# A change to a kernel

A Trainium2 kernel in raw Bass. Each change is traced through the code before it is run; then its result is given, and at the end why.

## The inputs

From the reference program:

~~~python
kernel_name = 'mk_flamingo_gated_d1_seqx_r4_573a83'
~~~

The reference program's inputs, by name, type and shape:

~~~text
x: float32 [16, 128, 256]
ctx_1024: float32 [16, 128, 256]
g_xattn: float32 [1]
g_ffn: float32 [1]
L0_xattn_Wq: float32 [256, 256]
L0_xattn_bq: float32 [256]
L0_xattn_Wk: float32 [256, 256]
L0_xattn_bk: float32 [256]
L0_xattn_Wv: float32 [256, 256]
L0_xattn_bv: float32 [256]
L0_xattn_Wo: float32 [256, 256]
L0_xattn_bo: float32 [256]
L0_ffn_Wg: float32 [256, 16]
L0_ffn_W1: float32 [16, 256, 512]
L0_ffn_b1: float32 [16, 512]
L0_ffn_W11: float32 [16, 256, 512]
L0_ffn_b11: float32 [16, 512]
L0_ffn_W2: float32 [16, 512, 256]
L0_ffn_b2: float32 [16, 256]
L0_ffn_Ws1: float32 [256, 1024]
L0_ffn_bs1: float32 [1024]
L0_ffn_Ws11: float32 [256, 1024]
L0_ffn_bs11: float32 [1024]
L0_ffn_Ws2: float32 [1024, 256]
L0_ffn_bs2: float32 [256]
~~~

## The kernel

This version passes the check below. Parts that the changes do not touch are left out, as marked.

~~~python
from contextlib import ExitStack
import concourse.bass as bass
from concourse import mybir
P = 128
F32 = mybir.dt.float32
F32R = mybir.dt.float32r
I32 = mybir.dt.int32
U32 = mybir.dt.uint32
ALU = mybir.AluOpType
ACT = mybir.ActivationFunctionType
AX = mybir.AxisListType
TILES = 16
D = 256
# ... lines 14 to 21 left out
E = 16
HID = 512
HC = HID // P
# ... lines 25 to 29 left out
PAIRS = TILES // 2
UNITS = 4
TOKENS = TILES * P
TOPK = 2
BLOCKS = (TOPK * TOKENS + E * (P - 1)) // P
ROWS = BLOCKS * P
XBUFS = 4
AHEAD = 6
LOOPED = (BLOCKS - 1 - AHEAD) // 4 * 4
ITEMS = E + 2
USLOTS = 2
WSLOTS = 3
UCOLS = 2 * DC * HID
DCOLS = HC * D
# ... lines 44 to 46 left out
GROUP = 4
PIECES = 2 * (PAIRS - 4)
GATHERS = 8
NEXT_PIECES = 4
PAD = TILES // 2
# ... lines 52 to 55 left out
C_ID, C_TRI, C_ONE, C_HM = 0, P, 2 * P, 3 * P
# ... lines 57 to 59 left out
CONSTS = C_IT + TILES
B_Q, B_K, B_V, B_S1, B_S11 = 0, DC, 2 * DC, 3 * DC, 3 * DC + SC
BIASES = 3 * DC + 2 * SC
def flamingo_layer(nc, x, ctx_t, attn_w, col_bias, bo, g_xattn, g_ffn, w_gate, up_w, down_w, expert_bias,
                   bs2, consts, out):
    es = ExitStack()
    with es:
        def sb(name, shape, dt=F32):
            return es.enter_context(nc.sbuf_tensor(name, shape, dt))
        def sem(name):
            return es.enter_context(nc.semaphore(name))
        sorted_x = nc.dram_tensor("sorted_x", (ROWS, D), F32, kind="Internal").ap()
        sorted_y = nc.dram_tensor("sorted_y", (ROWS, D), F32, kind="Internal").ap()
        big = es.enter_context(nc.psum_tensor("big", [P, 2, 2, 512], F32))
        mid = es.enter_context(nc.psum_tensor("mid", [P, 2, 512], F32))
        work = es.enter_context(nc.psum_tensor("work", [P, 512], F32))
        last = es.enter_context(nc.psum_tensor("last", [P, 512], F32))
        zbank = (last, work)
        const = sb("const", [P, CONSTS])
        ident = const[:, C_ID:C_ID + P]
        bias = sb("bias", [P, BIASES])
# ... lines 81 to 89 left out
        dring = sb("dring", [P, WSLOTS, DCOLS])
        bring = sb("bring", [P, WSLOTS, BCOLS])
        xsT_hi = sb("xsT_hi", [P, 2, D], F32R)
        xsT_lo = sb("xsT_lo", [P, 2, D], F32R)
# ... lines 94 to 97 left out
        chosen = sb("chosen", [P, TOPK, TILES, E])
        top2 = sb("top2", [P, TOPK, TILES])
        cnt = sb("cnt", [P, 2, E])
        oh = sb("oh", [P, PAD + TILES, E])
        run = sb("run", [P, 2, PAD + TILES, E])
        pre = sb("pre", [P, 2, E // 2 + E])
        pos_f = sb("pos_f", [P, TOPK, TILES])
        pos = sb("pos", [P, TOPK, TILES], U32)
        gate = sb("gate", [P, TOPK, TILES])
        gtmp = sb("gtmp", [P, 3, TILES])
        blk_f = sb("blk_f", [P, BLOCKS])
# ... lines 109 to 115 stand in the diff
            assert taken[0] <= ARENA, taken[0]
            return arena[:, taken[0] - cols:taken[0]]
        kblk = part(2 * RH * CTX).rearrange("p (s h k) -> p s h k", s=2, h=RH)
# ... lines 119 to 121 left out
        vpad = part(2 * UNITS * HG * CW).rearrange("p (s u h c) -> p s u h c", s=2, u=UNITS, h=HG)
# ... lines 123 to 132 left out
        gshT = part(2 * HC * 512).rearrange("p (s c n) -> p s c n", s=2, c=HC)
# ... lines 134 to 140 left out
        gg = part(2 * HID).rearrange("p (s n) -> p s n", s=2)
        gT = part(2 * HID).rearrange("p (s c n) -> p s c n", s=2, c=HC)
        xs = part(XBUFS * D).rearrange("p (s n) -> p s n", s=XBUFS)
        ysb = part(2 * D).rearrange("p (s n) -> p s n", s=2)
        raw = part(2 * UCOLS).rearrange("p (s n) -> p s n", s=2)
        gs_hi = u_hi[:, 0, 0:2 * 512].rearrange("p (s n) -> p s n", s=2)
        gs_lo = u_lo[:, 0, 0:2 * 512].rearrange("p (s n) -> p s n", s=2)
        d_hi, d_lo = u_hi[:, 0, 2 * 512:UCOLS], u_lo[:, 0, 2 * 512:UCOLS]
        wr_hi, wr_lo = [u[:, 1, 0:WR].rearrange("p (w c n) -> p w c n", w=3, c=DC) for u in (u_hi, u_lo)]
        ctx_hi, ctx_lo = [u[:, 1, WR:UCOLS].rearrange("p (c n) -> p c n", c=DC) for u in (u_hi, u_lo)]
# ... lines 151 to 156 stand in the diff
        xfs = sb("xfs", [P, 2, D])
        xfT = sb("xfT", [P, DC, 2 * P])
        wg_pad = sb("wg_pad", [P, DC, P])
# ... lines 160 to 177 left out
        gT_ready = sem("gT_ready")
# ... lines 179 to 190 left out
        xsT_ready = sem("xsT_ready")
# ... lines 192 to 212 left out
        d_hi_done = sem("d_hi_done")
        d_split = sem("d_split")
        gs_hi_ready = sem("gs_hi_ready")
        gs_lo_ready = sem("gs_lo_ready")
        gs_used = sem("gs_used")
        split_done = sem("split_done")
        xfT_hi_kept = sem("xfT_hi_kept")
        rows_hi = sem("rows_hi")
# ... lines 221 to 227 left out
        dve_step = sem("dve_step")
# ... lines 229 to 248 left out
        pt_ready = sem("pt_ready")
# ... lines 250 to 257 left out
        lg_taken = sem("lg_taken")
# ... lines 259 to 261 left out
        rank_ps = sem("rank_ps")
        totals_ps = sem("totals_ps")
        rank_taken = sem("rank_taken")
# ... lines 265 to 269 left out
        w_even = sem("w_even")
# ... lines 271 to 281 left out
        g_ready = sem("g_ready")
        gt_ps = sem("gt_ps")
        down_ps = sem("down_ps")
        y_ready = sem("y_ready")
# ... lines 286 to 289 left out
        gsh_ready = sem("gsh_ready")
        z_ps = sem("z_ps")
        z_taken = sem("z_taken")
# ... lines 293 to 299 left out
        combined = sem("combined")
        gates_ready = sem("gates_ready")
        stored = sem("stored")
# ... lines 303 to 309 stand in the diff
        LAST = PAIRS - 1
        @block.sync
        def _(sp):
            sp.dma_start(x_all[:, 0, :], x[:, 0, :]).then_inc(x_first_loaded, 16)
            sp.dma_start(const[:, C_ID:C_ID + P], consts[:, C_ID:C_ID + P]).then_inc(ident_loaded, 16)
            sp.dma_start(wqkvo[:, 1], attn_w[:, 1]).then_inc(k_w_loaded, 16)
            sp.dma_start(bias[:, :], col_bias).then_inc(bias_loaded, 16)
            sp.dma_start(wqkvo[:, 2], attn_w[:, 2]).then_inc(v_w_loaded, 16)
            sp.dma_start(const[:, C_ID + P:CONSTS], consts[:, C_ID + P:CONSTS]).then_inc(const_loaded, 16)
# ... lines 319 to 324 left out
            sp.dma_start(wg_pad[:, :, 0:E], w_gate).then_inc(wg_loaded, 16)
            def load_raw(i):
                sp.dma_start(raw[:, i % 2, :], up_w[i]).then_inc(raw_odd if i % 2 else raw_even, 16)
            def load_down(i):
                done = w_odd if i % 2 else w_even
                sp.dma_start(dring[:, i % WSLOTS, :], down_w[i]).then_inc(done, 16)
                if 0 < i <= E:
                    sp.dma_start(bring[:, i % WSLOTS, :], expert_bias[i - 1].partition_broadcast(P)).then_inc(done, 16)
            sp.wait_ge(exps_done, 1)
            sp.wait_ge(xs_zero, 1)
            for r in range(0, BLOCKS, ZROWS):
                n = min(ZROWS, BLOCKS - r)
                sp.dma_start(sorted_x[r * P:(r + n) * P, :].rearrange("(p t) n -> p t n", p=P),
                             dring[:, :, :].rearrange("p s (t n) -> p (s t) n", n=D)[:, 0:n, :]).then_inc(zeroed, 16)
# ... lines 339 to 342 left out
            sp.dma_start(bs2_bc[:, :], bs2.partition_broadcast(P)).then_inc(w_even, 16)
# ... lines 344 to 349 left out
            sp.wait_ge(split_done, 1)
# ... lines 351 to 355 left out
            sp.wait_ge(split_done, 2)
            sp.wait_ge(scattered, 16 * TOPK * GROUP)
            load_down(1)
            sp.wait_ge(w_even, 32)
            sp.wait_ge(scattered, 16 * TOPK * 2 * GROUP)
            load_down(2)
            sp.wait_ge(scattered, 16 * TILES * TOPK)
            for b in range(XBUFS):
                sp.dma_start(xs[:, b, :], sorted_x[b * P:(b + 1) * P, :]).then_inc(xs_loaded[b], 16)
            sp.wait_ge(table_ready, 1)
            for i in range(3, ITEMS):
                sp.wait_ge(split_done, i - 1)
                load_raw(i)
                sp.wait_ge(w_odd if i % 2 else w_even, 32 * (i // 2))
                if i == 3:
                    sp.wait_ge(z_ps, TILES)
# ... lines 372 to 380 left out
        def _(pe):
            mm, tr = nc.tensor.matmul, nc.tensor.transpose
# ... lines 383 to 396 left out
            def project_rounded(w, hi, lo, done):
                for m in range(DC):
                    for c in range(DC):
                        bank = work[:, m * 2 * P:(m + 1) * 2 * P]
                        w_hi, w_lo = wr_hi[:, w, c, m * P:(m + 1) * P], wr_lo[:, w, c, m * P:(m + 1) * P]
# ... lines 402 to 552 left out
            def shared_up(s, c, halves=range(2)):
                h, g = divmod(s, TILES // GROUP)
                n = HC * s + c
                if n >= 2 and 0 in halves:
                    pe.wait_ge(gsh_ready, n - 1)
                slot = (ITEMS - 1) % USLOTS if h else 0
                x_hi = [xfT_hi[:, k, GROUP * P * g:GROUP * P * (g + 1)] for k in range(DC)]
                x_lo = [xfT_lo[:, k, GROUP * P * g:GROUP * P * (g + 1)] for k in range(DC)]
                for w in halves:
                    for k in range(DC):
                        o = (w * DC + k) * HID + c * P
                        w_hi, w_lo = u_hi[:, slot, o:o + P], u_lo[:, slot, o:o + P]
                        mm(big[:, c % 2, w, :], w_hi, x_hi[k], start=(k == 0), stop=False)
                        mm(big[:, c % 2, w, :], w_hi, x_lo[k], start=False, stop=False)
# ... lines 567 to 587 stand in the diff
            pe.wait_ge(split_done, 1)
            pe.wait_ge(xfT_kept, 2)
            shared_up(0, 0)
            shared_up(0, 1, [0])
            pe.wait_ge(o_taken, 2 * LAST + 2)
            transpose_xf(LAST)
            shared_up(0, 1, [1])
# ... lines 595 to 623 stand in the diff
                slot = pe.snap(item % USLOTS)
                pe.wait_ge(split_done, pe.snap(item + 1))
                pe.wait_ge(w_even, pe.snap(32 * (item // 2) + 32))
                pe.wait_ge(w_odd, pe.snap(32 * ((item + 1) // 2)))
                pe.wait_ge(xsT_ready, b + 1)
# ... lines 629 to 638 left out
            def transpose_hidden(b, p):
                pe.wait_ge(g_ready, b + 1)
                if not (isinstance(b, int) and b < 1):
                    pe.wait_ge(gT_ready, b)
                for c in range(HC):
                    i = tr(mid[:, 0, c * P:(c + 1) * P], gg[:, p, c * P:(c + 1) * P], ident)
                i.then_inc(gt_ps, 1)
            def down(b, p):
                slot = pe.snap(item_of(b) % WSLOTS)
                pe.wait_ge(gT_ready, b + 1)
                if not (isinstance(b, int) and b < 1):
                    pe.wait_ge(y_ready, b)
                for c in range(HC):
                    i = mm(mid[:, 1, 0:D], gT[:, p, c, :], dring[:, slot, c * D:(c + 1) * D], start=(c == 0), stop=(c == HC - 1))
# ... lines 653 to 659 stand in the diff
                    up(n + 1, 1 - p)
                if rows:
# ... lines 662 to 674 stand in the diff
            transpose_hidden(0, 0)
            for n in range(1, 5):
# ... lines 677 to 680 left out
            for n in range(LOOPED + 1, BLOCKS - 1):
                slot(n, n % XBUFS, n + 3 < BLOCKS, True)
            pe.wait_ge(h_taken, BLOCKS)
            pe.wait_ge(split_done, ITEMS)
            shared_up(4, 0)
            transpose_hidden(BLOCKS - 1, (BLOCKS - 1) % 2)
# ... lines 687 to 718 stand in the diff
            act.dma_start(ctxT, ctx_t[0]).then_inc(ctx_loaded, 16)
            act.dma_start(wqkvo[:, 0], attn_w[:, 0]).then_inc(q_w_loaded, 16)
# ... lines 721 to 723 left out
            def exps(j, u):
                n = 4 * j + u
                act.wait_ge(negmax_ready, n + 1)
                if not (isinstance(n, int) and n < 2):
                    act.wait_ge(pt_ready, 2 * n - 2)
# ... lines 729 to 732 left out
            def copy_probs(j, u):
# ... lines 734 to 736 left out
                for g in range(1 if isinstance(j, int) and j == LAST and u > 0 else 2):
                    act.wait_ge(pt_ready, 2 * n + g + 1)
# ... lines 739 to 745 left out
            def round_xfT(j):
                act.wait_ge(xfT_ready, j + 1)
                nc.scalar.activation(xfT_hi[:, :, bass.ds(2 * P * j, 2 * P)], xfT[:, :, :], ACT.Copy).then_inc(xfT_hi_kept, 1)
# ... lines 749 to 794 left out
            for n in range(NEXT_PIECES):
                part = slice(n * UCOLS // NEXT_PIECES, (n + 1) * UCOLS // NEXT_PIECES)
                nc.scalar.activation(u_hi[:, 1, part], raw_first[:, part], ACT.Copy).then_inc(next_hi, 1)
            def shared_silu(s, c):
                n = HC * s + c
                o = B_S1 + HC * (s // (TILES // GROUP)) + c
                act.wait_ge(sh_ps, n + 1)
                if n >= 2:
# ... lines 803 to 817 stand in the diff
            def copy_hidden(b, p):
                act.wait_ge(gt_ps, b + 1)
                if not (isinstance(b, int) and b < 2):
                    act.wait_ge(down_ps, b - 1)
                nc.scalar.activation(gT[:, p, :, :].rearrange("p c n -> p (c n)"), mid[:, 0, :], ACT.Copy).then_inc(gT_ready, 1)
            def load_rows(b, q):
                act.wait_ge(xs_ps, b - XBUFS + 1)
                act.dma_start(xs[:, q, :], sorted_x[bass.ds(b * P, P), :]).then_inc(xs_loaded[q], 16)
            def store_rows(b, p):
                act.wait_ge(y_ready, b + 1)
# ... lines 828 to 845 left out
            with act.Fori(1, LOOPED // 4) as i:
                for q in range(1, 5):
# ... lines 848 to 864 stand in the diff
                act.dma_start(out[:, t, :], x_all[:, t, :]).then_inc(stored, 16)
            act.wait_ge(stored, 16 * TILES)
        @block.vector
        def _(dve):
# ... lines 869 to 871 left out
            def link(ins):
                links[0] += 1
                ins.then_inc(dve_step, 1)
                dve.wait_ge(dve_step, base[0] + links[0])
            def carry():
                v.memset(carrier[:, :], 0.0)
            def norm_var(src, mv, ve, nm, b, done):
# ... lines 879 to 884 left out
                v.tensor_scalar(ve[:, b:b + 1], mv[:, b, 1:2], EPS, None, ALU.add).then_inc(done, 1)
# ... lines 886 to 889 left out
            def ln1_apply(j, b):
# ... lines 891 to 893 left out
                v.tensor_scalar(xn[:, b, :], x_all[:, 2 * j + b, :], mv1[:, b, 0:1], rs1[:, b:b + 1],
                                ALU.subtract, ALU.mult).then_inc(xn_ready, 1)
            def add_attention(j, b, bank=work):
# ... lines 897 to 899 left out
                v.scalar_tensor_tensor(out=x_all[:, n, :], in0=bank[:, 0:D], scalar=tanh_g[:, 0:1], in1=x_all[:, n, :],
                                       op0=ALU.mult, op1=ALU.add).then_inc(o_taken, 1)
# ... lines 902 to 907 left out
            def ln2_apply(j, b):
# ... lines 909 to 912 left out
                v.tensor_scalar(xfs[:, b, :], x_all[:, n, :], mv2[:, b, 0:1], rs2[:, b:b + 1],
                                ALU.subtract, ALU.mult).then_inc(xf_ready, 1)
# ... lines 915 to 981 left out
            def choose(j):
# ... lines 983 to 986 left out
                for b in range(2):
                    ins = v.max(top8[:, b, :], logits[:, b, :])
                link(ins)
                carry()
                for b in range(2):
                    ins = v.max_index(idx8[:, b, :], top8[:, b, :], logits[:, b, :])
# ... lines 993 to 1009 left out
            def count_last():
                marks(EARLY, TILES)
                for t in range(EARLY, TILES):
                    ins = v.tensor_tensor(run[:, 0, PAD + t, :], run[:, 0, PAD + t - 1, :], oh[:, PAD + t, :], ALU.add)
# ... lines 1014 to 1081 left out
            v.memset(oh[:, 0:PAD, :], 0.0).then_inc(warm_zero, 1)
# ... lines 1083 to 1116 left out
                for q in range(2):
                    pair(2 * i + q, q, True, True, True)
            assert links[0] - before == LINKS, links[0] - before
# ... lines 1120 to 1141 stand in the diff
                    n = GROUP * s + t
                    tile = GROUP * g + t
# ... lines 1144 to 1150 stand in the diff
            for b in range(2):
                add_attention(LAST, b, last if b else work)
                ln2_stats(LAST, b)
# ... lines 1154 to 1158 left out
            shared_hidden(0, [0])
            copy_xfT(LAST)
            count_early()
            shared_hidden(0, [1])
            choose_copy(LAST)
            choose(LAST)
# ... lines 1165 to 1177 stand in the diff
            while step < E:
                link(v.tensor_tensor(pre[:, 1 - cur, AT:], pre[:, cur, AT:], pre[:, cur, AT - step:AT + E - step], ALU.add))
# ... lines 1180 to 1186 stand in the diff
            prod = rt[:, 1:1 + TOPK, :].rearrange("p k (t e) -> p k t e", t=TILES)
# ... lines 1188 to 1195 stand in the diff
            link(v.tensor_reduce(blk_f[:, :], blk_cmp[:, :, :], AX.X, ALU.add))
            v.tensor_scalar(blk_item[:, :], blk_f[:, :], float(E - 1), 1.0, ALU.min, ALU.add).then_inc(table_ready, 1)
            def next_lo(n):
                part = slice(n * UCOLS // NEXT_PIECES, (n + 1) * UCOLS // NEXT_PIECES)
# ... lines 1200 to 1218 stand in the diff
            link(v.tensor_scalar(gate[:, 0, :], gtmp[:, 0, :], tanh_g[:, 1:2], None, ALU.mult))
            v.tensor_tensor(gate[:, 1, :], gate[:, 0, :], gtmp[:, 1, :], ALU.mult).then_inc(gates_ready, 1)
            def slot_of(b):
                item = dve.value_load(blk_item[0:1, bass.ds(b, 1)], min_val=1, max_val=E)
                return dve.snap(item % WSLOTS)
            def add_biases(b, p):
                slot = slot_of(b)
                dve.wait_ge(up_ps, b + 1)
                if not (isinstance(b, int) and b < 2):
                    dve.wait_ge(s_ready, b - 1)
                    dve.wait_ge(g_ready, b - 1)
                v.tensor_tensor(hb1[:, p, :], big[:, p, 0, :], bring[:, slot, 0:HID], ALU.add).then_inc(h1_ready, 1)
                v.tensor_tensor(hb11[:, p, :], big[:, p, 1, :], bring[:, slot, HID:2 * HID], ALU.add).then_inc(h_taken, 1)
            def hidden(b, p):
# ... lines 1233 to 1236 left out
                v.tensor_tensor(gg[:, p, :], last[:, :], hb11[:, p, :], ALU.mult).then_inc(g_ready, 1)
            def add_out_bias(b, p):
# ... lines 1239 to 1242 left out
                v.tensor_tensor(ysb[:, p, :], mid[:, 1, 0:D], bring[:, slot, 2 * HID:BCOLS], ALU.add).then_inc(y_ready, 1)
            dve.wait_ge(table_ready, 1)
            def slot(n, q, rows, ahead):
# ... lines 1246 to 1248 left out
                if rows:
                    copy_rows(n + 3, 1 - p)
                if ahead:
# ... lines 1252 to 1258 stand in the diff
            copy_rows(3, 1)
            hidden(1, 1)
            for n in range(1, 5):
                slot(n, n % XBUFS, True, True)
            with dve.Fori(1, LOOPED // 4) as i:
                for q in range(1, 5):
# ... lines 1265 to 1277 stand in the diff
                dve.wait_ge(gathered[t // GROUP], 32 * GROUP)
                link(v.scalar_tensor_tensor(out=x_all[:, t, :], in0=yg[:, n, 0, :], scalar=gate[:, 0, t:t + 1], in1=x_all[:, t, :],
                                            op0=ALU.mult, op1=ALU.add))
                v.scalar_tensor_tensor(out=x_all[:, t, :], in0=yg[:, n, 1, :], scalar=gate[:, 1, t:t + 1], in1=x_all[:, t, :],
# ... lines 1282 to 1288 stand in the diff
                if n == 13:
# ... lines 1290 to 1303 stand in the diff
                    add_shared(3 + h)
            add_shared(7)
        @block.gpsimd
        def _(pool):
            g = nc.gpsimd
            def rstd1(j, tiles=slice(0, 2)):
                early = isinstance(j, int) and j < 2
                pool.wait_ge(ln1_var, 2 * j + tiles.stop)
# ... lines 1312 to 1320 left out
            def rstd2(j, tiles=slice(0, 2)):
                late = isinstance(j, int) and j >= LAST - 1
                pool.wait_ge(ln2_var, 2 * j + tiles.stop)
# ... lines 1324 to 1343 left out
            def bias_x(j):
                pool.wait_ge(xn_ready, 2 * j + 2)
                rows = x_all[:, bass.ds(2 * j, 2), :]
                g.tensor_tensor(rows, rows, bo_g.unsqueeze(1).to_broadcast([P, 2, D]), ALU.add).then_inc(x_biased, 1)
            def normalise(j, u):
# ... lines 1349 to 1351 left out
                g.tensor_tensor(probs[:, u % 2, 0:heads, :], probs[:, u % 2, 0:heads, :],
                                rinv[:, u % 2, 0:heads].unsqueeze(2).to_broadcast([P, heads, CTX]), ALU.mult).then_inc(probs_ready, 1)
            def keep_xfT(j):
                part = bass.ds(2 * P * j, 2 * P)
                if isinstance(j, int) and j >= LAST - 1:
                    pool.wait_ge(xfT_ready, j + 1)
                    g.tensor_tensor(xfT_hi[:, :, part], xfT[:, :, :],
                                    const[:, C_ONE:C_ONE + 1].unsqueeze(2).to_broadcast([P, DC, 2 * P]),
                                    ALU.mult).then_inc(xfT_hi_kept, 1)
                pool.wait_ge(xfT_hi_kept, j + 1)
                g.tensor_tensor(xfT_lo[:, :, part], xfT[:, :, :], xfT_hi[:, :, part], ALU.subtract).then_inc(xfT_kept, 1)
# ... lines 1363 to 1367 left out
            def split(before, source, slot, part, parts):
# ... lines 1369 to 1371 left out
                ins = g.tensor_tensor(u_lo[:, slot, n], source[:, n], u_hi[:, slot, n], ALU.subtract)
                if isinstance(part, int) and part == parts - 1:
                    ins.then_inc(split_done, 1)
            def split_projection(n, before):
                g.tensor_copy(wr_hi[:, n], wqkvo[:, n]).then_inc(w_hi_done, 1)
                pool.wait_ge(w_hi_done, before + 1)
                g.tensor_tensor(wr_lo[:, n], wqkvo[:, n], wr_hi[:, n], ALU.subtract).then_inc(w_split, 1)
# ... lines 1379 to 1415 left out
            g.memset(dring[:, :, :], 0.0).then_inc(xs_zero, 1)
# ... lines 1417 to 1420 left out
            g.tensor_tensor(head_mask[:, :], const[:, C_HM:C_HM + RH], const[:, C_HM + RH:C_HM + HG], ALU.add).then_inc(mask_ready, 1)
# ... lines 1422 to 1428 left out
            g.tensor_tensor(bo_g, bo_bc, tanh_g[:, 0:1].to_broadcast([P, D]), ALU.mult).then_inc(bo_ready, 1)
# ... lines 1430 to 1435 left out
            pair(LAST - 2, True, True, True, True, True)
            pair(LAST - 1, True, True, False, True)
            pair(LAST, False, True, False, True)
# ... lines 1439 to 1444 stand in the diff
            for t in range(TILES):
                for k in range(TOPK):
                    g.indirect_dma_start(out=sorted_x, out_offset=bass.IndirectOffsetOnAxis(ap=pos[:, k, t:t + 1], axis=0),
                                         in_=xf_all[:, t, :], in_offset=None).then_inc(scattered, 16)
                if t == GROUP - 1:
                    keep_xfT(LAST)
                if t % GROUP == GROUP - 1:
                    pool.wait_ge(scattered, 16 * TOPK * (t + 1))
            pool.wait_ge(raw_even, 16)
            pool.wait_ge(sh_ps, HC * TILES // GROUP)
            pool.wait_ge(split_done, 2)
# ... lines 1456 to 1463 left out
            with pool.Fori(0, (E - 2) // 2) as i:
                split_expert(2 * i + 3, 1)
                split_expert(2 * i + 4, 0)
            split_expert(ITEMS - 1, 1)
            pool.wait_ge(w_even, 32)
            g.tensor_tensor(bs2_bc[:, :], bs2_bc[:, :], tanh_g[:, 1:2].to_broadcast([P, D]), ALU.mult).then_inc(bs2_ready, 1)
            pool.wait_ge(bs2_ready, 1)
            pool.wait_ge(z_taken, TILES)
            for t in range(0, TILES, GROUP):
                rows = x_all[:, t:t + GROUP, :]
# ... lines 1474 to 1482 stand in the diff
                yg = yg_b if t >= GATHERS else yg_a
                for k in range(TOPK):
                    g.indirect_dma_start(out=yg[:, t % GATHERS, k, :], out_offset=None, in_=sorted_y,
                                         in_offset=bass.IndirectOffsetOnAxis(ap=pos[:, k, t:t + 1], axis=0)) \
                        .then_inc(gathered[t // GROUP], 16)
                if t % GROUP == GROUP - 1:
                    pool.wait_ge(gathered[t // GROUP], 16 * TOPK * GROUP)
def kernel(x, ctx_1024, g_xattn, g_ffn, L0_xattn_Wq, L0_xattn_bq, L0_xattn_Wk, L0_xattn_bk, L0_xattn_Wv, L0_xattn_bv,
# ... lines 1491 to 1521 left out
    ins = {
# ... lines 1523 to 1538 left out
~~~

## The check

Each version is built for the chip and then run in the instruction-level simulator with its race detector on. The run must end, and the outputs must be finite and agree with the reference within bounds. A version can fail by a data race, a semaphore race, a deadlock, NaN or inf, wrong values, a read of memory that it has not written, or a refusal by the build. The simulator fills memory that was never written with NaN and refuses most reads of bytes that still belong to an earlier tile. The race detector takes semaphore waits and drains, with what follows from them, as order. Queue order serves between TensorE's matmuls and transposes, except in the row-tile case below; on another engine it does not order a compute instruction's write after an earlier compute instruction's read, whatever the distance. It also counts as data races, when nothing orders them, two engines on one PSUM bank and 32-partition quadrant, reads included; two matmuls from different row tiles of one tiling mode into one bank and quadrant; and two Pool instructions in which different Q7 cores both read or both write the same 16 partitions, the cores being counted from each operand's start partition. A wait on an engine's compute instruction covers its earlier compute instructions. Most reads of SBUF or PSUM bytes last written under another tensor's name are refused, padding included.

## Change 1, to the kernel above

~~~diff
--- before.py
+++ after.py
@@ -109,7 +109,11 @@
         blk_item = sb("blk_item", [P, BLOCKS], I32)
         blk_end = sb("blk_end", [P, E], I32)
         ARENA = 16128
-        arena = sb("arena", [P, ARENA])
+        with nc.sbuf_tensor("arena", [P, ARENA], F32) as whole:
+            arena = whole
+        first_d = sb("first_d", [P, 2, DCOLS], F32R)
+        first_gs = sb("first_gs", [P, 2, 2, 512], F32R)
+        sb("arena_rest", [P, ARENA - 2 * DCOLS - 4 * 512])
         taken = [0]
         def part(cols):
             taken[0] += cols
@@ -151,6 +155,13 @@
         xnT_hi, xnT_lo = xsT_hi[:, :, :], xsT_lo[:, :, :]
         zeros = oh[:, 0:PAD, :].rearrange("p t e -> p (t e)")
         last_bank = (last, work, mid[:, 0, :], mid[:, 1, :])
+        first_bank = (work, last, mid[:, 0, :], mid[:, 1, :])
+        def hidden_chunk(n):
+            return gg[:, n % 2, :] if n < HC * TILES // GROUP else gshT[:, n // HC % 2, n % HC, :]
+        def rounded_chunk(n):
+            if n < HC * TILES // GROUP:
+                return first_gs[:, 0, n % 2, :], first_gs[:, 1, n % 2, :]
+            return gs_hi[:, n % 2, :], gs_lo[:, n % 2, :]
         raw_first = dring[:, 1:WSLOTS, :].rearrange("p s n -> p (s n)")
         yg_a = xf_all[:, :, :].rearrange("p (t k) n -> p t k n", k=TOPK)
         yg_b = arena[:, blocks_at:blocks_at + GATHERS * TOPK * D].rearrange("p (t k n) -> p t k n", t=GATHERS, k=TOPK)
@@ -303,7 +314,7 @@
         def chunk_used(engine, n):
             h, c = divmod(n, HC)
             if c == HC - 1:
-                engine.wait_ge(z_ps, TILES + GROUP * (h + 1))
+                engine.wait_ge(z_ps, GROUP * (h + 1))
             else:
                 engine.wait_ge(gs_used, (HC - 1) * h + c + 1)
         block = es.enter_context(nc.Block())
@@ -567,21 +578,34 @@
                         i = mm(big[:, c % 2, w, :], w_lo, x_hi[k], start=False, stop=(k == DC - 1))
                 if 1 in halves:
                     i.then_inc(sh_ps, 1)
-            def shared_ups(s):
-                for c in range(HC):
-                    shared_up(s, c)
-            def shared_down(s, tiles=range(GROUP)):
-                slot = (ITEMS - 1) % WSLOTS if s >= TILES // GROUP else 0
-                for t in tiles:
-                    n = GROUP * s + t
-                    if n >= 2:
-                        pe.wait_ge(z_taken, n - 1)
-                    for c in range(HC):
-                        if t == 0:
-                            pe.wait_ge(gsh_ready, HC * s + c + 1)
-                        i = mm(zbank[t % 2][:, 0:D], gshT[:, s % 2, c, t * P:(t + 1) * P], dring[:, slot, c * D:(c + 1) * D],
-                               start=(c == 0), stop=(c == HC - 1))
-                    i.then_inc(z_ps, 1)
+            def shared_down(n):
+                h, c = divmod(n, HC)
+                second = h >= TILES // GROUP
+                banks = last_bank if second else first_bank
+                hi, lo = rounded_chunk(n)
+                d = (d_hi, d_lo) if second else (first_d[:, 0, :], first_d[:, 1, :])
+                pe.wait_ge(gs_lo_ready, n + 1)
+                if n == 0:
+                    pe.wait_ge(d_split, 1)
+                    pe.wait_ge(lg_taken, PAIRS)
+                if n == HC * TILES // GROUP:
+                    pe.wait_ge(d_split, 2)
+                    pe.wait_ge(g_ready, BLOCKS)
+                    pe.wait_ge(xsT_ready, BLOCKS)
+                    pe.wait_ge(gT_ready, BLOCKS)
+                    pe.wait_ge(y_ready, BLOCKS)
+                for t in range(GROUP):
+                    if c == 0 and h > 0:
+                        pe.wait_ge(z_taken, GROUP * (h - 1) + t + 1)
+                    g_hi, g_lo = hi[:, t * P:(t + 1) * P], lo[:, t * P:(t + 1) * P]
+                    w_hi, w_lo = d[0][:, c * D:(c + 1) * D], d[1][:, c * D:(c + 1) * D]
+                    mm(banks[t][:, 0:D], g_hi, w_hi, start=(c == 0), stop=False)
+                    mm(banks[t][:, 0:D], g_hi, w_lo, start=False, stop=False)
+                    i = mm(banks[t][:, 0:D], g_lo, w_hi, start=False, stop=(c == HC - 1))
+                    if c == HC - 1:
+                        i.then_inc(z_ps, 1)
+                    elif t == GROUP - 1:
+                        i.then_inc(gs_used, 1)
             pe.wait_ge(lg_taken, LAST)
             project_out(LAST, 0)
             project_out(LAST, 1, last)
@@ -595,29 +619,27 @@
             router(LAST)
             shared_up(0, 2)
             pe.wait_ge(onehots_ready, 1)
-            mm(mid[:, 1, 0:E], const[:, C_ONE:C_ONE + P], run[:, 0, PAD + TILES - 1, :], start=True, stop=True).then_inc(totals_ps, 1)
-            mm(mid[:, 0, 0:E], const[:, C_TRI:C_TRI + P], run[:, 0, PAD + TILES - 1, :], start=True, stop=True).then_inc(rank_ps, 1)
+            mm(mid[:, 1, D:D + E], const[:, C_ONE:C_ONE + P], run[:, 0, PAD + TILES - 1, :], start=True, stop=True).then_inc(totals_ps, 1)
+            mm(mid[:, 0, D:D + E], const[:, C_TRI:C_TRI + P], run[:, 0, PAD + TILES - 1, :], start=True, stop=True).then_inc(rank_ps, 1)
             shared_up(0, 3)
+            shared_down(0)
             pe.wait_ge(xfT_kept, 4)
-            shared_up(1, 0)
-            shared_up(1, 1)
-            shared_up(1, 2)
-            shared_up(1, 3)
-            pe.wait_ge(w_even, 32)
-            shared_down(0)
+            for n in range(4, 8):
+                shared_up(1, n - 4)
+                shared_down(n - 3)
+            shared_down(5)
             pe.wait_ge(xfT_kept, PAIRS)
-            shared_ups(2)
-            shared_down(1)
-            shared_ups(3)
-            shared_down(2)
+            for n in range(8, 15):
+                shared_up(n // HC, n % HC)
+                shared_down(n - 2)
             def item_of(b):
                 return pe.value_load(blk_item[0:1, bass.ds(b, 1)], min_val=1, max_val=E)
-            def transpose_rows(b, q):
+            def transpose_rows(b, q, bank=work):
                 pe.wait_ge(xs_loaded[q], 4 * (b - q) + 16)
-                if not (isinstance(b, int) and b < 1):
+                if not (isinstance(b, int) and b <= 1):
                     pe.wait_ge(xsT_ready, b)
                 for c in range(DC):
-                    i = tr(work[:, c * P:(c + 1) * P], xs[:, q, c * P:(c + 1) * P], ident)
+                    i = tr(bank[:, c * P:(c + 1) * P], xs[:, q, c * P:(c + 1) * P], ident)
                 i.then_inc(xs_ps, 1)
             def up(b, p):
                 item = item_of(b)
@@ -653,7 +675,6 @@
                 i.then_inc(down_ps, 1)
             pe.wait_ge(table_ready, 1)
             pe.wait_ge(rank_taken, 1)
-            pe.wait_ge(z_taken, 3 * GROUP)
             def slot(n, q, rows, ahead):
                 p = q % 2
                 if ahead:
@@ -662,13 +683,16 @@
                     transpose_rows(n + 3, (q + 3) % XBUFS)
                 transpose_hidden(n, p)
                 down(n - 1, 1 - p)
-            transpose_rows(0, 0)
-            shared_down(3, range(1))
-            transpose_rows(1, 1)
+            shared_up(3, 3)
+            pe.wait_ge(gsh_ready, HC * TILES // GROUP - 1)
+            transpose_rows(0, 0, big[:, 0, 0, :])
+            transpose_rows(1, 1, big[:, 0, 1, :])
+            for n in range(13, 16):
+                shared_down(n)
+            pe.wait_ge(xsT_ready, 2)
+            pe.wait_ge(gsh_ready, HC * TILES // GROUP)
             up(0, 0)
-            pe.wait_ge(xsT_ready, 2)
-            shared_down(3, range(1, GROUP))
-            pe.wait_ge(z_taken, 4 * GROUP)
+            pe.wait_ge(z_taken, TILES)
             transpose_rows(2, 2)
             up(1, 1)
             transpose_rows(3, 3)
@@ -687,32 +711,11 @@
             down(BLOCKS - 2, BLOCKS % 2)
             shared_up(4, 1)
             down(BLOCKS - 1, (BLOCKS - 1) % 2)
-            def last_down(n):
-                h, c = divmod(n, HC)
-                pe.wait_ge(gs_lo_ready, n + 1)
-                if n == 0:
-                    pe.wait_ge(d_split, 1)
-                    pe.wait_ge(g_ready, BLOCKS)
-                    pe.wait_ge(xsT_ready, BLOCKS)
-                    pe.wait_ge(gT_ready, BLOCKS)
-                    pe.wait_ge(y_ready, BLOCKS)
-                for t in range(GROUP):
-                    if c == 0 and h > 0:
-                        pe.wait_ge(z_taken, TILES + GROUP * (h - 1) + t + 1)
-                    g_hi, g_lo = gs_hi[:, n % 2, t * P:(t + 1) * P], gs_lo[:, n % 2, t * P:(t + 1) * P]
-                    w_hi, w_lo = d_hi[:, c * D:(c + 1) * D], d_lo[:, c * D:(c + 1) * D]
-                    mm(last_bank[t][:, 0:D], g_hi, w_hi, start=(c == 0), stop=False)
-                    mm(last_bank[t][:, 0:D], g_hi, w_lo, start=False, stop=False)
-                    i = mm(last_bank[t][:, 0:D], g_lo, w_hi, start=False, stop=(c == HC - 1))
-                    if c == HC - 1:
-                        i.then_inc(z_ps, 1)
-                    elif t == GROUP - 1:
-                        i.then_inc(gs_used, 1)
             for n in range(2, 4 * HC):
                 shared_up(4 + n // HC, n % HC)
-                last_down(n - 2)
-            last_down(4 * HC - 2)
-            last_down(4 * HC - 1)
+                shared_down(14 + n)
+            shared_down(8 * HC - 2)
+            shared_down(8 * HC - 1)
         @block.scalar
         def _(act):
             act.dma_start(x_all[:, 1, :], x[:, 1, :]).then_inc(x_second_loaded, 16)
@@ -803,15 +806,29 @@
                     act.wait_ge(gsh_ready, n - 1)
                 nc.scalar.activation(sil[:, c % 2, :], big[:, c % 2, 0, :], ACT.Silu, bias=bias[:, o:o + 1]) \
                     .then_inc(silu_ready, 1)
-            for s in range(4):
-                for c in range(HC):
-                    shared_silu(s, c)
+            def round_hidden(n):
+                act.wait_ge(gsh_ready, n + 1)
+                if n >= 2:
+                    chunk_used(act, n - 2)
+                nc.scalar.activation(rounded_chunk(n)[0], hidden_chunk(n), ACT.Copy).then_inc(gs_hi_ready, 1)
+            shared_silu(0, 0)
+            round_hidden(0)
+            shared_silu(0, 1)
+            round_hidden(1)
+            shared_silu(0, 2)
+            for n in range(3, 8):
+                shared_silu(n // HC, n % HC)
+                round_hidden(n - 1)
+            round_hidden(7)
+            for n in range(8, 16):
+                shared_silu(n // HC, n % HC)
+                round_hidden(n)
             act.wait_ge(gate_exp_in, 1)
             nc.scalar.activation(gtmp[:, 1, :], gtmp[:, 0, :], ACT.Exp).then_inc(gate_exp, 1)
             def silu(b, p):
                 act.wait_ge(h1_ready, b + 1)
                 if isinstance(b, int) and b < 1:
-                    act.wait_ge(z_taken, 4 * GROUP - 1)
+                    act.wait_ge(z_taken, 4 * GROUP)
                 else:
                     act.wait_ge(g_ready, b)
                 nc.scalar.activation(last[:, :], hb1[:, p, :], ACT.Silu).then_inc(s_ready, 1)
@@ -848,17 +865,11 @@
                     slot(4 * i + q, q % XBUFS, True, True, True)
             for n in range(LOOPED + 1, BLOCKS):
                 slot(n, n % XBUFS, n + AHEAD < BLOCKS, True, n + 1 < BLOCKS)
-            def round_hidden(n):
-                h, c = divmod(n, HC)
-                act.wait_ge(gsh_ready, TILES + n + 1)
-                if n >= 2:
-                    chunk_used(act, n - 2)
-                nc.scalar.activation(gs_hi[:, n % 2, :], gshT[:, h % 2, c, :], ACT.Copy).then_inc(gs_hi_ready, 1)
             for n in range(4 * HC):
                 shared_silu(4 + n // HC, n % HC)
                 if n < 2:
                     store_rows(BLOCKS - 2 + n, (BLOCKS + n) % 2)
-                round_hidden(n)
+                round_hidden(TILES + n)
             for t in range(TILES - 2, TILES):
                 act.wait_ge(combined, t + 1)
                 act.wait_ge(z_taken, TILES + t + 1)
@@ -1120,22 +1131,26 @@
             base[0] = (LAST // 2 - 2) * LINKS
             pair(LAST - 1, 0, True, True, False)
             pair(LAST, 1, False, True, False)
-            def copy_rows(b, p):
+            def copy_rows(b, p, bank=work):
                 dve.wait_ge(xs_ps, b + 1)
                 if not (isinstance(b, int) and b < 2):
                     dve.wait_ge(up_ps, b - 1)
-                v.tensor_copy(xsT_hi[:, p, :], work[:, 0:D]).then_inc(rows_hi, 1)
+                v.tensor_copy(xsT_hi[:, p, :], bank[:, 0:D]).then_inc(rows_hi, 1)
                 dve.wait_ge(rows_hi, b + 1)
-                v.tensor_tensor(xsT_lo[:, p, :], work[:, 0:D], xsT_hi[:, p, :], ALU.subtract).then_inc(xsT_ready, 1)
+                v.tensor_tensor(xsT_lo[:, p, :], bank[:, 0:D], xsT_hi[:, p, :], ALU.subtract).then_inc(xsT_ready, 1)
             def shared_hidden(s, chunks):
                 for c in chunks:
                     n = HC * s + c
                     o = B_S11 + HC * (s // (TILES // GROUP)) + c
                     dve.wait_ge(silu_ready, n + 1)
-                    if 2 <= s < 6:
-                        dve.wait_ge(z_ps, GROUP * (s - 1))
-                    v.scalar_tensor_tensor(out=gshT[:, s % 2, c, :], in0=big[:, c % 2, 1, :], scalar=bias[:, o:o + 1],
+                    if n >= 2:
+                        dve.wait_ge(gs_lo_ready, n - 1)
+                    v.scalar_tensor_tensor(out=hidden_chunk(n), in0=big[:, c % 2, 1, :], scalar=bias[:, o:o + 1],
                                            in1=sil[:, c % 2, :], op0=ALU.add, op1=ALU.mult).then_inc(gsh_ready, 1)
+            def keep_rest(n):
+                hi, lo = rounded_chunk(n)
+                dve.wait_ge(gs_hi_ready, n + 1)
+                v.tensor_tensor(lo, hidden_chunk(n), hi, ALU.subtract).then_inc(gs_lo_ready, 1)
             def add_shared(s, tiles=range(GROUP)):
                 h, g = divmod(s, TILES // GROUP)
                 for t in tiles:
@@ -1144,7 +1159,7 @@
                     dve.wait_ge(z_ps, n + 1)
                     if h > 0 and g > 1:
                         dve.wait_ge(combined, min(tile + 1, TILES - GROUP - 1) if g == 2 else tile + 1)
-                    bank = last_bank[t] if h > 0 else zbank[t % 2]
+                    bank = last_bank[t] if h > 0 else first_bank[t]
                     v.scalar_tensor_tensor(out=x_all[:, tile, :], in0=bank[:, 0:D], scalar=tanh_g[:, 1:2],
                                            in1=x_all[:, tile, :], op0=ALU.mult, op1=ALU.add).then_inc(z_taken, 1)
                     dve.wait_ge(z_taken, n + 1)
@@ -1165,13 +1180,14 @@
             take_choice(LAST)
             count_last().then_inc(onehots_ready, 1)
             v.tensor_tensor(gtmp[:, 0, :], top2[:, 1, :], top2[:, 0, :], ALU.subtract).then_inc(gate_exp_in, 1)
+            keep_rest(0)
             shared_hidden(0, [2])
             def r3(i):
                 return rt[:, i, :].rearrange("p (t e) -> p t e", t=TILES)
             ROUND = float(1 << 23)
             AT = E // 2
             dve.wait_ge(totals_ps, 1)
-            link(v.tensor_scalar(cnt[:, 0, :], mid[:, 1, 0:E], P / 2 - 0.5, 1.0 / P, ALU.add, ALU.mult))
+            link(v.tensor_scalar(cnt[:, 0, :], mid[:, 1, D:D + E], P / 2 - 0.5, 1.0 / P, ALU.add, ALU.mult))
             link(v.tensor_scalar(cnt[:, 1, :], cnt[:, 0, :], ROUND, None, ALU.add))
             link(v.tensor_scalar(pre[:, 0, AT:], cnt[:, 1, :], -ROUND, 1.0, ALU.add, ALU.max))
             cur, step = 0, 1
@@ -1180,7 +1196,7 @@
                 cur, step = 1 - cur, 2 * step
             ends, starts = pre[:, cur, AT:], pre[:, cur, AT - 1:AT + E - 1]
             dve.wait_ge(rank_ps, 1)
-            v.scalar_tensor_tensor(out=cnt[:, 0, :], in0=starts, scalar=float(P), in1=mid[:, 0, 0:E], op0=ALU.mult, op1=ALU.add) \
+            v.scalar_tensor_tensor(out=cnt[:, 0, :], in0=starts, scalar=float(P), in1=mid[:, 0, D:D + E], op0=ALU.mult, op1=ALU.add) \
                 .then_inc(rank_taken, 1)
             dve.wait_ge(rank_taken, 1)
             link(v.tensor_tensor(r3(0), run[:, 0, PAD - 1:PAD + TILES - 1, :], cnt[:, 0, :].unsqueeze(1).to_broadcast([P, TILES, E]), ALU.add))
@@ -1188,8 +1204,11 @@
             link(v.tensor_tensor(prod, chosen[:, :, :, :], r3(0).unsqueeze(1).to_broadcast([P, TOPK, TILES, E]), ALU.mult))
             link(v.tensor_reduce(pos_f[:, :, :].rearrange("p k t -> p (k t)"), prod.rearrange("p k t e -> p (k t) e"), AX.X, ALU.add))
             v.tensor_copy(pos[:, :, :], pos_f[:, :, :]).then_inc(pos_ready, 1)
+            keep_rest(1)
             shared_hidden(0, [3])
+            keep_rest(2)
             shared_hidden(1, [0])
+            keep_rest(3)
             v.tensor_copy(blk_end[:, :], ends)
             link(v.tensor_tensor(blk_cmp[:, :, :], ends.unsqueeze(1).to_broadcast([P, BLOCKS, E]),
                                  const[:, C_IB:C_IB + BLOCKS].unsqueeze(2).to_broadcast([P, BLOCKS, E]), ALU.is_le))
@@ -1200,19 +1219,28 @@
                 dve.wait_ge(next_hi, n + 1)
                 return v.tensor_tensor(u_lo[:, 1, part], raw_first[:, part], u_hi[:, 1, part], ALU.subtract)
             next_lo(0)
-            for n in range(1, NEXT_PIECES):
-                shared_hidden(1, [n])
-                ins = next_lo(n)
-            ins.then_inc(split_done, 1)
+            shared_hidden(1, [1])
+            keep_rest(4)
+            next_lo(1)
+            next_lo(2)
+            shared_hidden(1, [2])
+            next_lo(3).then_inc(split_done, 1)
             dve.wait_ge(w_even, 32)
             add_shared(0)
-            shared_hidden(2, range(HC))
-            add_shared(1)
-            shared_hidden(3, range(HC))
-            add_shared(2)
-            copy_rows(0, 0)
-            add_shared(3, range(1))
-            copy_rows(1, 1)
+            keep_rest(5)
+            shared_hidden(1, [3])
+            keep_rest(6)
+            keep_rest(7)
+            for n in range(8, 15):
+                shared_hidden(n // HC, [n % HC])
+                if n % HC == 1:
+                    add_shared(n // HC - 1)
+                keep_rest(n)
+            shared_hidden(3, [3])
+            copy_rows(0, 0, big[:, 0, 0, :])
+            keep_rest(15)
+            copy_rows(1, 1, big[:, 0, 1, :])
+            add_shared(3)
             dve.wait_ge(gate_exp, 1)
             link(v.tensor_scalar(gtmp[:, 2, :], gtmp[:, 1, :], 1.0, None, ALU.add))
             link(v.reciprocal(gtmp[:, 0, :], gtmp[:, 2, :]))
@@ -1252,7 +1280,6 @@
                     hidden(n + 1, 1 - p)
                 add_out_bias(n - 1, 1 - p)
             add_biases(0, 0)
-            add_shared(3, range(1, GROUP))
             copy_rows(2, 0)
             hidden(0, 0)
             add_biases(1, 1)
@@ -1265,13 +1292,9 @@
                     slot(4 * i + q, q % XBUFS, True, True)
             for n in range(LOOPED + 1, BLOCKS):
                 slot(n, n % XBUFS, n + 3 < BLOCKS, n + 1 < BLOCKS)
-            def keep_rest(n):
-                h, c = divmod(n, HC)
-                dve.wait_ge(gs_hi_ready, n + 1)
-                v.tensor_tensor(gs_lo[:, n % 2, :], gshT[:, h % 2, c, :], gs_hi[:, n % 2, :], ALU.subtract).then_inc(gs_lo_ready, 1)
             shared_hidden(4, [0])
             add_out_bias(BLOCKS - 1, (BLOCKS - 1) % 2)
-            keep_rest(0)
+            keep_rest(TILES)
             shared_hidden(4, [1])
             def combine(t):
                 n, yg = t % GATHERS, yg_b if t >= GATHERS else yg_a
@@ -1282,7 +1305,7 @@
                                        op0=ALU.mult, op1=ALU.add).then_inc(combined, 1)
             dve.wait_ge(gates_ready, 1)
             dve.wait_ge(bs2_added, TILES // GROUP)
-            keep_rest(1)
+            keep_rest(TILES + 1)
             tiles_at = {6: (0, 1), 7: (2, 3), 9: (4, 5), 11: (6, 7), 12: (8, 9, 10), 13: (11,), 14: (12, 13), 15: (15,)}
             for n in range(2, 4 * HC):
                 h, c = divmod(n, HC)
@@ -1290,14 +1313,14 @@
                     add_shared(3 + h)
                 shared_hidden(4 + h, [c])
                 if n == 9:
-                    keep_rest(n)
+                    keep_rest(TILES + n)
                     add_shared(3 + h)
                 if n == 4 * HC - 1:
-                    keep_rest(n)
+                    keep_rest(TILES + n)
                 for t in tiles_at.get(n, ()):
                     combine(t)
                 if n != 9 and n != 4 * HC - 1:
-                    keep_rest(n)
+                    keep_rest(TILES + n)
                 if n == 4 * HC - 2:
                     combine(TILES - 2)
                 if h > 0 and c == 1 and n not in (9, 13):
@@ -1439,6 +1462,13 @@
             keep_xfT(LAST - 1)
             for b in range(2):
                 rstd2(LAST, slice(b, b + 1))
+            def split_down(n, source, hi, lo):
+                g.tensor_copy(hi, source).then_inc(d_hi_done, 1)
+                pool.wait_ge(d_hi_done, n)
+                g.tensor_tensor(lo, source, hi, ALU.subtract).then_inc(d_split, 1)
+            pool.wait_ge(w_even, 32)
+            pool.wait_ge(pt_ready, 2 * UNITS * PAIRS)
+            split_down(1, dring[:, 0, :], first_d[:, 0, :], first_d[:, 1, :])
             pool.wait_ge(pos_ready, 1)
             pool.wait_ge(xf_kept, 16 * TILES)
             pool.wait_ge(zeroed, 16 * ZDMAS)
@@ -1474,9 +1504,7 @@
                 g.tensor_tensor(rows, rows, bs2_bc[:, :].unsqueeze(1).to_broadcast([P, GROUP, D]), ALU.add).then_inc(bs2_added, 1)
             pool.wait_ge(up_ps, BLOCKS)
             pool.wait_ge(w_odd, 32 * (ITEMS // 2 - 1) + 16)
-            g.tensor_copy(d_hi, dring[:, (ITEMS - 1) % WSLOTS, :]).then_inc(d_hi_done, 1)
-            pool.wait_ge(d_hi_done, 1)
-            g.tensor_tensor(d_lo, dring[:, (ITEMS - 1) % WSLOTS, :], d_hi, ALU.subtract).then_inc(d_split, 1)
+            split_down(2, dring[:, (ITEMS - 1) % WSLOTS, :], d_hi, d_lo)
             pool.wait_ge(y_st_even, 16 * ((BLOCKS + 1) // 2))
             pool.wait_ge(y_st_odd, 16 * (BLOCKS // 2))
             for t in range(TILES):
~~~

### Trace

1. Hunks in order.
- Arena: the `arena` tensor is opened and closed. `first_d` (2*DCOLS = 2048 columns), `first_gs` (2048 columns) and `arena_rest` are then allocated in the freed space.
- New helpers: `first_bank = (work, last, mid[:, 0, :], mid[:, 1, :])`, `hidden_chunk` (gg slots for n < 16, gshT after) and `rounded_chunk`.
- `chunk_used`: the z_ps base loses TILES.
- PE: `shared_down(n)` works per chunk over four banks with hi/lo operands. The totals and rank matmuls move to columns D:D+E of mid. Shared ups and downs are re-interleaved, and rows 0 and 1 transpose into big. `last_down` goes.
- ACT: `round_hidden` serves all 32 chunks.
- DVE: `keep_rest` is moved up and interleaved, `copy_rows` takes a bank, and the totals and rank reads move to D:D+E.
- Pool: `split_down` runs twice, with d_hi_done and d_split counting 1 then 2.

2. Does `first_d` or `first_gs` overwrite live attention data? Pool writes first_d after `pool.wait_ge(pt_ready, 2 * UNITS * PAIRS)` = 64. That is the last probability transpose on PE, so the score matmuls before it are covered. ACT writes first_gs after gsh_ready 1, which follows shared_up(0, 0), itself issued after project_out(LAST). The offsets of the parts in lines 119 to 140 are left out, so exactly which names lie beneath is not visible. Nothing printed shows a stale read: gshT is used only from n = 16 and is written there before it is read.

3. Are the counters consistent? First pass: z_ps rises by 4 for each h and reaches 16 at h = 3. gs_used rises by 3 for each h and reaches 12. round_hidden(16) needs chunk 14: divmod gives h=3, c=2, so gs_used 12 is met. round_hidden(17) needs chunk 15: z_ps 16 is met. SP's `sp.wait_ge(z_ps, TILES)` still means the end of the first pass. split_down(1) waits for d_hi_done 1 and split_down(2) for 2. The second-pass PE waits for d_split 2. The counts agree.

4. Are the gg slots and rounded slots reused safely? shared_hidden(n) waits for gs_lo_ready n-1, which is keep_rest(n-2), and that follows ACT's read by way of gs_hi_ready. At n = 2 the wait is 1, and keep_rest(0) precedes it on DVE. At n = 9 the wait is 8, and keep_rest(7) precedes it. The hi slot is guarded by chunk_used(n-2). The lo slot is guarded because keep_rest(n) waits for gs_hi_ready n+1, which follows that same guard. These close.

5. Can the new interleave deadlock?
- First trips: DVE's keep_rest(0) needs ACT's round_hidden(0), which needs gsh_ready 1 only.
- Middle: add_shared(0) needs z_ps 4 from shared_down(3), issued at n = 6. There shared_up(1, 2) needs gsh_ready 5, and shared_hidden(1, [0]) has supplied it. keep_rest(4) needs shared_down(2), issued at n = 5, which is reachable.
- End: keep_rest(14) needs shared_down(12), at PE's n = 14. copy_rows(0) needs a transpose gated by gsh_ready 15, which was given at n = 14. keep_rest(15) needs shared_down(13), which is issued after the transposes and does not wait on copy_rows.
No cycle shows.

6. Are rows 0 and 1 in big safe? They go to big[:, 0, 0] and big[:, 0, 1]. The last users there were ACT and DVE for chunk 14, and `pe.wait_ge(gsh_ready, HC * TILES // GROUP - 1)` = 15 covers both. up(0, 0) overwrites them after `pe.wait_ge(xsT_ready, 2)`. Ordered.

7. Is the new sharing of mid's banks ordered? mid is [P, 2, 512] in fp32, so mid[:, 0, :] and mid[:, 1, :] are one 2 KiB bank each. PE issues, in order:
- shared_up(0, 2);
- totals into `mid[:, 1, D:D + E]`;
- rank into `mid[:, 0, D:D + E]`;
- shared_up(0, 3);
- shared_down(0), whose t = 2 and t = 3 matmuls write mid[:, 0, 0:256] and mid[:, 1, 0:256].
DVE reads the totals in `link(v.tensor_scalar(cnt[:, 0, :], mid[:, 1, D:D + E], ...))`, and later the rank with `in1=mid[:, 0, D:D + E]`, which increments rank_taken. The columns are disjoint, so no value is overwritten. The banks and all four partition quadrants are the same, however. The Trainium skill's PSUM page says a TensorE write and a VectorE read on one bank and quadrant collide even at disjoint columns, and that the guard must go by bank and quadrant.

8. What holds shared_down(0) back until those reads? Its waits are gs_lo_ready 1, d_split 1 and lg_taken PAIRS.
- gs_lo_ready 1 comes from `keep_rest(0)`, which DVE issues before `shared_hidden(0, [2])` and before `dve.wait_ge(totals_ps, 1)`. It covers nothing later.
- d_split 1 comes from Pool after w_even 32 and pt_ready 64. It is placed before `pool.wait_ge(pos_ready, 1)`, so it does not depend on DVE's rank work.
- lg_taken concerns the logits, and `choose(LAST)` comes earlier in DVE's stream than count_last.
- `pe.wait_ge(gsh_ready, n - 1)` in shared_up(0, 3) has n = 3, so the value is 2: shared_hidden(0, [1]), again before the totals read.
- For c = 0, h = 0 the z_taken wait is skipped.
`pe.wait_ge(rank_taken, 1)` stands only after the whole shared loop, next to table_ready.

9. Does anything indirect order it? shared_up(0, 2) needs gsh_ready 1 and the rank matmuls need onehots_ready, both earlier on DVE. The first PE wait that follows the rank read is gs_lo_ready 2 in shared_down(1), since keep_rest(1) stands after pos_ready. That is one chunk late. DVE must work through about four doubling steps of the prefix sum between the totals read and the rank read, while PE has only shared_up(0, 3) before the t = 2 matmuls. Even a lucky schedule gives no semaphore path.

10. Would a missing bit or value fail first? start=True on mid clears only has_written bits, and totals and rank are single complete matmuls whose data stays. F32R operands are paired hi with hi or lo throughout. No build refusal or NaN appears in the printed lines.

11. Weighing. Buffers, counters and interleave close on the printed lines. The finding is the unordered pair in mid: PE's shared_down(0) at t = 2 and t = 3 against DVE's reads of rank and totals, in the same banks and quadrants, with rank_taken waited for only afterwards. The arena overlay rests partly on omitted offsets and ranks well below. The forecast is a data race reported on a PSUM bank of mid.

Verdict before the run: it fails with a data race (chance of passing: 7 in 100).

### Result

The version failed with a data race.

~~~text
PsumBankConflict: PSUM bank conflict (core 0): PE WRITE(mid) and the earlier DVE READ(mid) both use PSUM bank 5, partitions 0-31, and nothing orders them: the earlier instruction is DVE instruction #431 and engine PE is only synchronized with DVE instructions through #429.
Prior Instruction I-6174 : DVE TensorScalarPtr wait:S[totals_ps]>=1 out=[dt.float32@cnt_set:[[32, 128], [1, 16]]] in=[dt.float32@mid_set+768:[[1024, 128], [1, 16]], 63.5, 0.0078125] op0=AluOpType.add reverse0=False op1=AluOpType.mult reverse1=False apply_transpose=False is_tensor_scalar_addr=False is_scalar_tensor_tensor=False is_tensor_tensor_scan=False negate_second_output=False  update:S[dve_step]++1
Current Instruction I-1568 :  PE Matmult out=[dt.float32@mid_set+512:[[1024, 128], [1, 256]]] in=[dt.float32r@first_d_set:[[2048, 128], [1, 256]], dt.float32r@first_gs_set+384:[[2048, 128], [1, 128]]] start_tensor_calc=True stop_tensor_calc=False tile_size=(128, 128) tile_position=(0, 0) 
~~~

## Trying a fix

Step 8 found this: DVE's totals read at `mid_set+768` shares bank 5 with PE's t = 3 matmul at `mid_set+512`; PE is synchronized through #429, not #431. Before that first write PE needs `rank_taken` 1, which covers both reads, so bank 4 is mended too.

~~~diff
--- before.py
+++ after.py
@@ -589,4 +589,5 @@
                     pe.wait_ge(d_split, 1)
                     pe.wait_ge(lg_taken, PAIRS)
+                    pe.wait_ge(rank_taken, 1)
                 if n == HC * TILES // GROUP:
                     pe.wait_ge(d_split, 2)
~~~

The wait puts both DVE reads before every write of `shared_down(0)`. It closes no cycle: on the way to `rank_taken`, DVE needs chunk 0 rounded, `shared_up(0, 2)`, totals and rank, all issued earlier. Counts and space stay as they are. The remaining risk is a second fault hidden by this one, chiefly where `first_d` and `first_gs` lie over arena parts with omitted offsets, or an earlier use of `work` or `last`. Chance of passing: 85 in 100.

The patched version passed the check.

The run confirms that one wait for `rank_taken` is enough for the check; the patched version was not run on a chip. It cures the fault, covering the unnamed t = 2 pair as well. It gives up a possible overlap of DVE's rank work with the t = 0 and t = 1 matmuls, which do not touch `mid`. The later `pe.wait_ge(rank_taken, 1)` is now redundant; no other place to mend shows.

## Why change 1 failed

The deciding rule is that PSUM is guarded by bank and quadrant, not by address; it comes from the PSUM page of the Trainium skill. That page reports error 1004 and mostly wrong data for colliding reads, so a chip is harmed where the two overlap in time.

Before the change, the first pass accumulated in `zbank = (last, work)`; in the printed lines PE next wrote `mid` after the rank matmul only behind `rank_taken`.

The trace in hindsight. Steps 7 to 9 decided it, and their finding holds.

One detail of step 9 is false: PE has not only `shared_up(0, 3)` before the t = 2 matmuls, since the six matmuls of t = 0 and t = 1 in `shared_down(0)` come first too. None of them waits on DVE's reads, so the finding stands.

The patched version keeps the buffers, counters and interleave of steps 2 to 6, so the check's verdict on them is settled there. Step 2 rested on left-out arena offsets and on reading `pt_ready` as the end of the score work; the pass settles that for the simulator only.

To carry over. When an accumulation is widened onto PSUM banks that still hold small results at other columns, find a wait, or a chain of waits, that orders the last read of those results before the first matmul into the same bank and quadrant, since bank and quadrant decide, and check whether an existing wait for that read now stands too late.
